# Routing in both FFN layers: payload splitting moved out of the expert choice, sigmoid maximum replaced by a minimum of 1+exp, and first-phase rank steps reordered

A Trainium2 kernel in raw Bass, reviewed for correctness before it was run.

## The reference

~~~python
import numpy as np
import jax
import jax.numpy as jnp
def _softmax(x, axis=-1):
    return jax.nn.softmax(x, axis=axis)
def _gelu(x):
    return jax.nn.gelu(x, approximate=True)
def _silu(x):
    return jax.nn.silu(x)
def _sigmoid(x):
    return jax.nn.sigmoid(x)
def _layernorm(x, axis=-1, eps=1e-05):
    m = jnp.mean(x, axis=axis, keepdims=True)
    v = jnp.var(x, axis=axis, keepdims=True)
    return (x - m) / jnp.sqrt(v + eps)
def _scatter_add(tgt, idx, src, axis=0):
    return tgt.at[idx].add(src)
def _segment_sum(src, seg, n):
    return jax.ops.segment_sum(src, seg, n)
kernel_name = 'mk_macaron_d1_jaxref_r8_7b8864'
def setup_inputs(seed: int=0):
    np.random.seed(seed)
    _w = jnp.asarray
    def _L0_attn_setup():
        import jax, jax.numpy as jnp
        import numpy as np
        B, S, E, H, G = (2, 256, 256, 16, 4)
        D = E // H
        key = jax.random.key(seed)
        ks = jax.random.split(key, 7)
        scale = 1.0 / np.sqrt(E)
        x = jax.random.normal(ks[0], (B, S, E), dtype=jnp.float32)
        Wq = jax.random.normal(ks[1], (H, E, D), dtype=jnp.float32) * scale
        bq = jax.random.normal(ks[2], (H, D), dtype=jnp.float32) * 0.02
        Wk = jax.random.normal(ks[3], (G, E, D), dtype=jnp.float32) * scale
        bk = jax.random.normal(ks[4], (G, D), dtype=jnp.float32) * 0.02
        Wv = jax.random.normal(ks[5], (G, E, D), dtype=jnp.float32) * scale
        bv = jax.random.normal(ks[6], (G, D), dtype=jnp.float32) * 0.02
        return {'x': x, 'Wq': Wq, 'bq': bq, 'Wk': Wk, 'bk': bk, 'Wv': Wv, 'bv': bv}
    _L0_attn_in = _L0_attn_setup()
    def _L0_ffn_setup():
        import jax, jax.numpy as jnp
        import numpy as np
        H, I, E = (256, 512, 8)
        B, S = (2, 256)
        key = jax.random.key(seed)
        ks = jax.random.split(key, 5)
        scale = 0.02
        return {'hidden_states': jax.random.normal(ks[0], (B, S, H), dtype=jnp.float32), 'router_w': jax.random.normal(ks[1], (H, E), dtype=jnp.float32) * scale, 'gate_w': jax.random.normal(ks[2], (E, H, I), dtype=jnp.float32) * scale, 'up_w': jax.random.normal(ks[3], (E, H, I), dtype=jnp.float32) * scale, 'down_w': jax.random.normal(ks[4], (E, I, H), dtype=jnp.float32) * scale}
    _L0_ffn_in = _L0_ffn_setup()
    _d = {'L0_attn_x': _L0_attn_in['x'], 'L0_attn_Wq': _L0_attn_in['Wq'], 'L0_attn_bq': _L0_attn_in['bq'], 'L0_attn_Wk': _L0_attn_in['Wk'], 'L0_attn_bk': _L0_attn_in['bk'], 'L0_attn_Wv': _L0_attn_in['Wv'], 'L0_attn_bv': _L0_attn_in['bv'], 'L0_ffn_router_w': _L0_ffn_in['router_w'], 'L0_ffn_gate_w': _L0_ffn_in['gate_w'], 'L0_ffn_up_w': _L0_ffn_in['up_w'], 'L0_ffn_down_w': _L0_ffn_in['down_w']}
    _x0 = _d['L0_attn_x']
    _d['L0_attn_x'] = jax.random.normal(jax.random.fold_in(jax.random.key(seed), 1), (8, 256, 256), dtype=_x0.dtype)
    del _x0
    return _d
def reference(L0_attn_x, L0_attn_Wq, L0_attn_bq, L0_attn_Wk, L0_attn_bk, L0_attn_Wv, L0_attn_bv, L0_ffn_router_w, L0_ffn_gate_w, L0_ffn_up_w, L0_ffn_down_w):
    def _L0_attn_ref(x, Wq, bq, Wk, bk, Wv, bv):
        import jax, jax.numpy as jnp
        import numpy as np
        B, S, E, H, G = (2, 256, 256, 16, 4)
        D = E // H
        h, e, d = Wq.shape
        g = Wk.shape[0]
        per = h // g
        s = x.shape[1]
        q = jnp.einsum('bse,hed->bhsd', x, Wq) + bq[None, :, None, :]
        kg = jnp.einsum('bse,ged->bgsd', x, Wk) + bk[None, :, None, :]
        vg = jnp.einsum('bse,ged->bgsd', x, Wv) + bv[None, :, None, :]
        k = jnp.repeat(kg, per, axis=1)
        v = jnp.repeat(vg, per, axis=1)
        scores = jnp.einsum('bhqd,bhkd->bhqk', q, k) * (1.0 / np.sqrt(d))
        causal = jnp.triu(jnp.ones((s, s), dtype=bool), k=1)
        scores = jnp.where(causal[None, None, :, :], -jnp.inf, scores)
        attn = jax.nn.softmax(scores, axis=-1)
        out = jnp.einsum('bhqk,bhkd->bhqd', attn, v)
        return out.transpose(0, 2, 1, 3).reshape(x.shape[0], s, h * d)
    def _L0_ffn_ref(hidden_states, router_w, gate_w, up_w, down_w):
        import jax, jax.numpy as jnp
        import numpy as np
        H, I, E = (256, 512, 8)
        B, S = (2, 256)
        hidden_shape = hidden_states.shape
        x = hidden_states.reshape(-1, hidden_shape[-1])
        route = jax.nn.sigmoid(x @ router_w)
        max_ind = jnp.argmax(route, axis=1)
        max_prob = jnp.take_along_axis(route, max_ind[:, None], axis=1)
        out = jnp.zeros_like(x)
        num_experts = gate_w.shape[0]
        for e in range(num_experts):
            mask = (max_ind == e)[:, None]
            h = jax.nn.silu(x @ gate_w[e]) * (x @ up_w[e])
            out = out + jnp.where(mask, h @ down_w[e], 0.0)
        out = out * max_prob
        return out.reshape(hidden_shape)
    x = L0_attn_x
    x = x + 0.5 * _L0_ffn_ref(_layernorm(x, axis=-1), L0_ffn_router_w, L0_ffn_gate_w, L0_ffn_up_w, L0_ffn_down_w)
    x = x + _L0_attn_ref(_layernorm(x, axis=-1), L0_attn_Wq, L0_attn_bq, L0_attn_Wk, L0_attn_bk, L0_attn_Wv, L0_attn_bv)
    x = x + 0.5 * _L0_ffn_ref(_layernorm(x, axis=-1), L0_ffn_router_w, L0_ffn_gate_w, L0_ffn_up_w, L0_ffn_down_w)
    return x
_drawn_inputs = setup_inputs
def setup_inputs(seed=0):
    import zlib
    import numpy as np
    out = dict(_drawn_inputs(seed))
    spreads = {}
    factors = {'L0_attn_bq': 8.0,
     'L0_attn_bk': 8.0,
     'L0_ffn_router_w': 4.376,
     'L0_ffn_gate_w': 4.08,
     'L0_ffn_up_w': 4.045,
     'L0_ffn_down_w': 4.043}
    for name, (base, spread) in spreads.items():
        noise = np.random.default_rng([zlib.crc32(name.encode()), seed]).standard_normal(out[name].shape)
        drawn = base * np.exp(spread * noise) if base else spread * noise
        out[name] = jnp.asarray(drawn.astype(out[name].dtype))
    for name, factor in factors.items():
        out[name] = (out[name] * factor).astype(out[name].dtype)
    return out
~~~

## The kernel before

This version passed the check below.

Parts that the change does not touch are left out, as marked.

~~~python
from contextlib import ExitStack
import concourse.bass as bass
import numpy as np
from concourse import mybir
F32 = mybir.dt.float32
BF16 = mybir.dt.bfloat16
I32 = mybir.dt.int32
ALU = mybir.AluOpType
ACT = mybir.ActivationFunctionType
AX = mybir.AxisListType
P = 128
B, S, H = 8, 256, 256
T = B * S
NT = T // P
C = H // P
TB = S // P
NE, I = 8, 512
IC = I // P
BA = 5
TA = TB * BA
NO = 14
SUB = 32
NQ = P // SUB
NP = 2 * NE + 1
MIX = 15
NSB = NE + NO
NS = 2 * NE + NO
WE = 3 * C * I
NH, NG, D = 16, 4, 16
HG = NH // NG
PAD = 2 * T
EPS = 1e-5
RSQRT_MAGIC = float(0x5F3759DF)
NEG = -1e30
Q_PART = (0, 0, 0, 2, 1, 1)
K_PART = (2, 1, 0, 0, 0, 1)
KROWS = len(Q_PART) * D
EARLY = 3
WARM = 10
WARM_ARM = 8
WARM_REST = 6
DOUBLE = 5
FIRST_HALF = 2 * NG
AHEAD = NG + 3
SCORES = 3 * NG + 3
WARM_FRONT = 7
WARM_WAIT = 12
PHASE_TILES = ((0, TA), (TA, NT))
NV = 11
XG, OB, QB, VB = NE, 4, 3, 4
FIRST_B = (6, 6)
FIRST = 5
STAGE = 8
SLOTS = 4
LOGIT_BANK = (3, 0, 0)
LOGIT_ROUNDS = ((0, 4), (4, 5), (5, 8))
SIDE = (0, 2)
SLOT_STEP = (5, 6)
FINAL = B - 1
NQV = 4
QW = 64
NQB = S // QW
LATE = NH // 4 * B - 8
PAIRS = NG // 2
LATE_PAIR = PAIRS * B - 3
CONST = {"ident": P, "desc": NE, "lower": NE * NE, "srow": NSB, "base": NE, "end": NE, "over": NE, "prow": 1, "pick": 2 * P // 4}
CONST_AT = dict(zip(CONST, np.cumsum([0] + list(CONST.values())[:-1]).tolist()))
CONST_N = sum(CONST.values())
CONSTB = {"identb": P, "before": P, "ones": P, "iota": P, "toks": NT * 2, "mask": 2 * P}
CONSTB_AT = dict(zip(CONSTB, np.cumsum([0] + list(CONSTB.values())[:-1]).tolist()))
CONSTB_N = sum(CONSTB.values())
# ... lines 72 to 89 left out
def constants():
# ... lines 91 to 116 left out
    put(b, CONSTB_AT, "mask", np.tile(np.where(half[None, :] > half[:, None], NEG, 0.0), (P // QW, 2 * P // QW)))
    return f, b
def macaron(nc, x, wq, bq, wkv, bk, bv, router, wall, constf, constb, onerow,
            out):
    with ExitStack() as ctx:
        def sb(name, shape, dt=F32):
            return ctx.enter_context(nc.sbuf_tensor(name, shape, dt))
        def sem(name):
            return ctx.enter_context(nc.semaphore(name))
        def dram(name, shape, dt=F32):
            return nc.dram_tensor(name, shape, dt).ap()
# ... lines 128 to 130 left out
        W = sb("W", [P, NE * WE])
# ... lines 132 to 174 left out
        J = sb("J", [P, NT, NSB], BF16)
        R1 = sb("R1", [P, NT, P], BF16)
        JV = sb("JV", [P, 2 * 3 * S], BF16)
# ... lines 178 to 222 left out
        V = sb("V", [P, VB, TB, NG, 2 * D])
# ... lines 224 to 229 left out
        OT = sb("OT", [P, 4, S])
# ... lines 231 to 235 left out
        bank = [ctx.enter_context(nc.psum_tensor(f"bank{i}", [P, 512], F32)) for i in range(8)]
        bankm = bank[6][:, 0:P].bitcast(BF16)
        def cst(name):
            return cf[:, CONST_AT[name]:CONST_AT[name] + CONST[name]]
        def cstb(name):
            return cb[:, CONSTB_AT[name]:CONSTB_AT[name] + CONSTB[name]]
        ident, identb = cst("ident"), cstb("identb")
# ... lines 243 to 326 left out
        LN_GROUPS = (((0, BA), (BA, B)), ((0, 1), (1, 2), (2, 5)))
# ... lines 328 to 335 left out
        def ln_stats(k, i, seen):
            t0, t1 = tiles(k, i)
            nc.vector.wait_ge(dve, seen[0])
            for t in range(t0, t1):
                nc.vector.bn_aggr(mv[:, t, :], bn[:, t, :]).then_inc(dve, 1)
            seen[0] += t1 - t0
            nc.vector.wait_ge(dve, seen[0])
# ... lines 343 to 345 left out
        def link(ins, seen):
            seen[0] += 1
            ins.then_inc(dve, 1)
            nc.vector.wait_ge(dve, seen[0])
        def mark(ins, seen):
            seen[0] += 1
            ins.then_inc(dve, 1)
# ... lines 353 to 421 left out
        def round_guess(b, eng, count, seen):
            eng.wait_ge(s_st[2], aggregated(b))
            v = of_round(ve[:], b)
            eng.tensor_scalar(v, of_round(mv[:, :, 1], b), EPS, None, ALU.add).then_inc(count, 1)
            seen[0] += 1
            eng.wait_ge(count, seen[0])
# ... lines 428 to 431 left out
        def round_last(seen):
            round_stats(FINAL, seen)
            round_guess(FINAL, nc.vector, dve, seen)
            newton_dve(of_round(ve[:], FINAL), of_round(rsf, FINAL), of_round(nw[:], FINAL), s_rs[2], seen)
        def round_newton(b, seen, steps=range(3)):
            if 0 in steps:
                round_guess(b, nc.gpsimd, pool, seen)
            newton(of_round(ve[:], b), of_round(rsf, b), of_round(nw[:], b), s_rs[2], seen, steps)
        def round_stats(b, seen):
            round_stats_done(b, seen)
            round_aggr(b, seen)
        def ln_apply(b, eng=nc.vector, which=range(TB)):
            done, n = (s_rs[1], 1 + (b >= 1) + (b >= 2)) if b < 5 else (s_rs[2], b - 4)
            eng.wait_ge(done, n)
            if b >= 2:
                eng.wait_ge(s_xp[1], b - 1)
                eng.wait_ge(s_xn, TB * b)
            for i in which:
                t = TB * b + i
                eng.tensor_scalar(xn[:, b % 2, i, :], xt[:, t, :], mv[:, t, 0:1], rsf[:, t:t + 1],
                                  ALU.subtract, ALU.mult).then_inc(s_xn, 1)
        def ln_transpose(k, b, ps):
            if k == 0:
# ... lines 455 to 477 left out
        def centre_dve():
            v = nc.vector
            v.wait_ge(s_wc, 1)
            v.tensor_tensor(wrc[:], wr[:], bank[5][:, 0:NE].unsqueeze(1).to_broadcast([P, C, NE]),
                            ALU.subtract).then_inc(s_wc, 1)
            v.wait_ge(s_wc, 2)
            v.wait_ge(s_const, 1)
# ... lines 485 to 548 left out
        def logits_copy(b, ps):
            a = nc.scalar
            a.wait_ge(s_lp[1], b + 1)
            a.copy(lg[:, TB * b:TB * b + TB], ps[:, 0:TB * NE].rearrange("p (t e) -> p t e", e=NE)).then_inc(s_ls, 1)
        def route_scale(l, phase):
            v = nc.vector
            t0, t1 = PHASE_TILES[phase]
            if l == 0:
                v.wait_ge(s_lp[0], 2 + phase)
                v.wait_ge(s_rs[0], phase + 1)
                raw = bank[(4, 3)[phase]][:, t0 * NE:t1 * NE].rearrange("p (t e) -> p t e", e=NE)
            else:
                v.wait_ge(s_ls, t1 // TB)
                v.wait_ge(s_rs[2], (t1 // TB + 1, FINAL)[phase])
                raw = lg[:, t0:t1]
            v.tensor_tensor(sg[:, t0:t1], raw, rsf[:, t0:t1].unsqueeze(2).to_broadcast([P, t1 - t0, NE]),
                            ALU.mult).then_inc(s_sg[l], 1)
        def route_exp(l, phase):
            a = nc.scalar
            t0, t1 = PHASE_TILES[phase]
            a.wait_ge(s_sg[l], phase + 1)
            a.activation(sg[:, t0:t1], sg[:, t0:t1], ACT.Exp, scale=-1.0).then_inc(s_ex[l], 1)
        def rows_written(eng, phase):
            if phase == 0:
                eng.wait_ge(s_rowa, 16 * BA)
            else:
                eng.wait_ge(s_rowb, 16 * (B - BA))
        def write_rows(eng, b):
            eng.wait_ge(a_x3, PAIRS * (b + 1))
            eng.dma_start(rows[S * b:S * b + S, :].rearrange("(t p) f -> p t f", p=P),
                          xt[:, TB * b:TB * b + TB, :]).then_inc(s_rowa if b < BA else s_rowb, 16)
        def route_choice(l, phase, seen, parts=(0, 1, 2)):
            v = nc.vector
            t0, t1 = PHASE_TILES[phase]
            n = t1 - t0
            sgt, eqt, pmt, payt, prt, valst = (a[:, t0:t1] for a in (sg, eq, pm, pay, pr, vals))
            mxt = payt[:, :, 0]
            desc = cst("desc").unsqueeze(1).to_broadcast([P, n, NE])
            if 0 in parts:
                mark(v.tensor_copy(payt[:, :, 1], mv[:, t0:t1, 0]), seen)
                mark(v.tensor_copy(payt[:, :, 2], rsf[:, t0:t1]), seen)
                v.wait_ge(s_ex[l], phase + 1)
                link(v.tensor_scalar(sgt, sgt, 1.0, None, ALU.add), seen)
                link(v.reciprocal(sgt, sgt), seen)
                link(v.tensor_reduce(mxt, sgt, AX.X, ALU.max), seen)
            if 1 in parts:
                link(v.tensor_tensor(eqt, sgt, mxt.unsqueeze(2).to_broadcast([P, n, NE]), ALU.is_equal), seen)
                link(v.tensor_tensor(eqt, eqt, desc, ALU.mult), seen)
                link(v.tensor_reduce(pmt, eqt, AX.X, ALU.max), seen)
                v.tensor_tensor(oh[:, t0:t1], desc, pmt.unsqueeze(2).to_broadcast([P, n, NE]),
                                ALU.is_equal).then_inc(s_oh[l], 1)
            if 2 in parts:
                mark(v.tensor_copy(valst[:, :, 0:2], cstb("toks").rearrange("p (t k) -> p t k", k=2)[:, t0:t1]), seen)
                link(v.tensor_copy(valst[:, :, 2:5], payt), seen)
                link(v.tensor_tensor(prt, payt, valst[:, :, 2:5], ALU.subtract), seen)
                link(v.tensor_copy(valst[:, :, 5:8], prt), seen)
                mark(v.tensor_tensor(valst[:, :, 8:11], prt, valst[:, :, 5:8], ALU.subtract), seen)
        def first_values(l, seen):
            v = nc.vector
            v.wait_ge(dve, seen[0])
            v.wait_ge(s_oh[l], 1)
            v.tensor_tensor(V1, oh[:, 0:TA].unsqueeze(2).to_broadcast([P, TA, NV, NE]),
                            vals[:, 0:TA].unsqueeze(3).to_broadcast([P, TA, NV, NE]), ALU.mult).then_inc(s_ja[l], 1)
        def first_ranks(l, seen, ranks):
            v = nc.vector
            v.wait_ge(s_ra[l], 1)
            link(v.tensor_tensor(rg[:, 0:TA], ranks[:, 0:TA * NE].rearrange("p (t e) -> p t e", e=NE),
                                 oh[:, 0:TA], ALU.mult), seen)
            link(v.tensor_reduce(pa[:], rg[:, 0:TA], AX.X, ALU.max), seen)
            mark(v.tensor_copy(rk[:, 0:TA], ranks[:, 0:TA * NE].rearrange("p (t e) -> p t e", e=NE)), seen)
            h = TA // 2
            for t in (0, h):
                v.tensor_tensor(R1[:, t:t + h, :], cstb("iota").unsqueeze(1).to_broadcast([P, h, P]),
                                pa[:, t:t + h].unsqueeze(2).to_broadcast([P, h, P]),
                                ALU.is_equal).then_inc(s_ja[l], 1)
        def slots(l, phase, seen, ps):
            v = nc.vector
            j0, n = ((0, NE), (NE, NSB))[phase]
            done = (s_ia, s_ib)[phase][l]
            v.wait_ge((s_sa, s_sb)[phase][l], 1)
            link(v.tensor_copy(sl[:, :, 0:n], ps[:, 0:NV * n].rearrange("p (k j) -> p k j", k=NV)), seen)
            link(v.scalar_tensor_tensor(out=tf[:, 0:n], in0=sl[:, 0, 0:n], scalar=float(PAD), in1=sl[:, 1, 0:n],
                                        op0=ALU.add, op1=ALU.add), seen)
            v.tensor_scalar(gidx[:, j0:j0 + n], tf[:, 0:n], float((TA * P, T)[phase] - 1), None,
                            ALU.min).then_inc(done, 1)
            v.tensor_copy(sidx[:, j0:j0 + n], tf[:, 0:n]).then_inc(done, 1)
            msj = ms[:, :, j0:j0 + n]
            link(v.tensor_tensor(msj, sl[:, 2:5, 0:n], sl[:, 5:8, 0:n], ALU.add), seen)
            link(v.tensor_tensor(msj, msj, sl[:, 8:11, 0:n], ALU.add), seen)
            if phase == 0:
                mark(v.tensor_copy(na[:, 0, :], ps[:, NV * NE:NV * NE + NE]), seen)
            link(v.tensor_scalar(msj[:, 0], msj[:, 0], 0.5, None, ALU.mult), seen)
        def rest_places(l, seen, ranks):
            v = nc.vector
            v.wait_ge(s_nb[l], 1)
            v.wait_ge(dve, seen[0])
            mark(v.tensor_tensor(na[:, 1, :], ranks[:, P + NE:P + 2 * NE], na[:, 0, :], ALU.add), seen)
            mark(v.tensor_tensor(rk[:, TA:NT], ranks[:, TA * NE:P].rearrange("p (t e) -> p t e", e=NE),
                                 na[:, 0, :].unsqueeze(1).to_broadcast([P, NT - TA, NE]), ALU.add), seen)
            link(v.tensor_scalar(bt[:, 3, :], na[:, 0, :], float(P), None, ALU.min), seen)
            link(v.tensor_tensor(rem[:, 0, :], na[:, 1, :], bt[:, 3, :], ALU.subtract), seen)
            mark(v.tensor_tensor(bt[:, 2, :], cst("base"), bt[:, 3, :], ALU.subtract), seen)
            lower = cst("lower").rearrange("p (e f) -> p e f", e=NE)
            link(v.tensor_scalar(no[:], rem[:, 0, :], float(P), float(SUB - 1 - P), ALU.max, ALU.add), seen)
            link(v.tensor_scalar(no[:], no[:], SUB.bit_length() - 1, None, ALU.arith_shift_right), seen)
            link(v.tensor_tensor(lw[:], no[:].unsqueeze(1).to_broadcast([P, NE, NE]), lower, ALU.mult), seen)
            link(v.tensor_reduce(bt[:, 0, :], lw[:], AX.X, ALU.add), seen)
            link(v.tensor_tensor(bt[:, 1, :], bt[:, 0, :], no[:], ALU.add), seen)
            mark(v.scalar_tensor_tensor(out=bt[:, 3, :], in0=bt[:, 0, :], scalar=float(SUB), in1=cst("over"),
                                        op0=ALU.mult, op1=ALU.add), seen)
            mark(v.tensor_scalar(bt[:, 4, :], bt[:, 0, :], float(NQ), None, ALU.min), seen)
            link(v.tensor_scalar(bt[:, 5, :], bt[:, 1, :], float(NQ), None, ALU.min), seen)
            link(v.tensor_tensor(bt[:, 5, :], bt[:, 5, :], bt[:, 4, :], ALU.subtract), seen)
            link(v.scalar_tensor_tensor(out=rem[:, 1, :], in0=bt[:, 5, :], scalar=-float(SUB), in1=rem[:, 0, :],
                                        op0=ALU.mult, op1=ALU.add), seen)
            link(v.tensor_scalar(tl[:], rem[:, 1, :], float(P), -1.0, ALU.max, ALU.add), seen)
            link(v.tensor_scalar(tl[:], tl[:], P.bit_length() - 1, None, ALU.arith_shift_right), seen)
            mark(v.scalar_tensor_tensor(out=bt[:, 6, :], in0=bt[:, 5, :], scalar=float(SUB), in1=cst("end"),
                                        op0=ALU.mult, op1=ALU.add), seen)
            mark(v.tensor_tensor(bt[:, 7, :], bt[:, 5, :], bt[:, 0, :], ALU.add), seen)
            link(v.tensor_tensor(lw[:], tl[:].unsqueeze(1).to_broadcast([P, NE, NE]), lower, ALU.mult), seen)
            mark(v.tensor_scalar(bt[:, 7, :], bt[:, 7, :], -float(SUB), float(P), ALU.mult, ALU.add), seen)
            link(v.tensor_reduce(bt[:, 8, :], lw[:], AX.X, ALU.add), seen)
            mark(v.tensor_tensor(bt[:, 4, :], bt[:, 8, :], tl[:], ALU.add), seen)
            link(v.scalar_tensor_tensor(out=bt[:, 7, :], in0=bt[:, 8, :], scalar=float(P), in1=bt[:, 7, :],
                                        op0=ALU.mult, op1=ALU.add), seen)
        def rest_positions(l, seen):
            v = nc.vector
            def by_expert(a):
                return a.unsqueeze(1).to_broadcast([P, NT, NE])
            link(v.tensor_tensor(rk[:], rk[:], by_expert(bt[:, 2, :]), ALU.add), seen)
            link(v.tensor_tensor(rg[:], rk[:], by_expert(cst("end")), ALU.is_ge), seen)
            mark(v.tensor_tensor(sg[:], rk[:], by_expert(bt[:, 6, :]), ALU.is_ge), seen)
            link(v.tensor_tensor(rg[:], rg[:], by_expert(bt[:, 3, :]), ALU.mult), seen)
            link(v.tensor_tensor(rg[:], rg[:], rk[:], ALU.add), seen)
            link(v.tensor_tensor(sg[:], sg[:], by_expert(bt[:, 7, :]), ALU.mult), seen)
            link(v.tensor_tensor(rg[:], rg[:], sg[:], ALU.add), seen)
            link(v.tensor_tensor(rg[:], rg[:], oh[:], ALU.mult), seen)
            mark(v.tensor_scalar(gone[:], pa[:], float(P), -float(P * NS), ALU.is_lt, ALU.mult), seen)
            link(v.tensor_reduce(pos[:], rg[:], AX.X, ALU.add), seen)
            link(v.tensor_tensor(pos[:, 0:TA], pos[:, 0:TA], gone[:], ALU.add), seen)
            link(v.tensor_copy(ip[:, 0, :], pos[:]), seen)
            mark(v.tensor_scalar(ip[:, 1, :], ip[:, 0, :], P.bit_length() - 1, None, ALU.arith_shift_right), seen)
            link(v.tensor_scalar(ip[:, 2, :], ip[:, 0, :], P - 1, None, ALU.bitwise_and), seen)
            mark(v.tensor_copy(jt[:], ip[:, 1, :]), seen)
            link(v.tensor_copy(rb[:], ip[:, 2, :]), seen)
        def rest_onehots(l):
            v = nc.vector
            v.tensor_tensor(J[:], jt[:].unsqueeze(2).to_broadcast([P, NT, NSB]),
                            cst("srow")[:, 0:NSB].unsqueeze(1).to_broadcast([P, NT, NSB]),
                            ALU.is_equal).then_inc(s_jj[l], 1)
            h = NT // 2
            for t in (0, h):
                v.tensor_tensor(R1[:, t:t + h, :], cstb("iota").unsqueeze(1).to_broadcast([P, h, P]),
                                rb[:, t:t + h].unsqueeze(2).to_broadcast([P, h, P]),
                                ALU.is_equal).then_inc(s_jb[l], 1)
        def rest_values(l, quarters):
            v = nc.vector
            v.wait_ge(s_jj[l], 1)
            h = NT // NQV
            for t in (h * i for i in quarters):
                v.tensor_tensor(J1[:, t:t + h], J[:, t:t + h].unsqueeze(2).to_broadcast([P, h, NV, NSB]),
                                vals[:, t:t + h].unsqueeze(3).to_broadcast([P, h, NV, NSB]),
                                ALU.mult).then_inc(s_jb[l], 1)
        def rest_experts(l, seen):
            v = nc.vector
            link(v.tensor_tensor(eq4[:], bt[:, 1, :].unsqueeze(1).to_broadcast([P, NQ, NE]),
                                 cst("srow")[:, 0:NQ].unsqueeze(2).to_broadcast([P, NQ, NE]), ALU.is_le), seen)
            link(v.tensor_reduce(ef4[:, 0, :], eq4[:], AX.X, ALU.add), seen)
            link(v.tensor_scalar(ef4[:, 1, :], ef4[:, 0, :], float(NE - 1), float(P), ALU.min, ALU.mult), seen)
            v.tensor_scalar(widx[:], ef4[:, 1, :], cst("prow"), None, ALU.add).then_inc(s_us[l], 1)
            n = NO - 1
            link(v.tensor_tensor(eg[:], bt[0:1, 4, :].unsqueeze(1).to_broadcast([1, n, NE]),
                                 cst("srow")[0:1, 0:n].unsqueeze(2).to_broadcast([1, n, NE]), ALU.is_le), seen)
            link(v.tensor_reduce(ef[:, 0, :], eg[:], AX.X, ALU.add), seen)
            link(v.tensor_scalar(ef[:, 1, :], ef[:, 0, :], float(NE - 1), float(WE), ALU.min, ALU.mult), seen)
            v.tensor_copy(eoff[:, 0:n], ef[:, 1, :]).then_inc(s_us[l], 1)
            v.tensor_copy(eoff[:, n:n + 1], bt[0:1, 4, NE - 1:NE]).then_inc(s_us[l], 1)
        def warm(n=WARM, ps=bank[3]):
            for i in range(n):
                nc.tensor.matmul(ps[:], identb, cb[:, 0:4 * P], start=True, stop=True)
        def first_ranks_pe(l, ranks, counts):
            pe = nc.tensor
            pe.wait_ge(s_oh[l], 1)
            first_counts_pe(counts)
            n = TA * NE
            o2 = oh[:].rearrange("p t e -> p (t e)")[:, 0:n]
            pe.matmul(ranks[:, 0:n], cstb("before"), o2, start=True, stop=False)
            for s in range(1, TA):
                last = pe.matmul(ranks[:, s * NE:n], cstb("ones"), o2[:, 0:n - s * NE],
                                 start=False, stop=(s == TA - 1))
            last.then_inc(s_ra[l], 1)
        def first_counts_pe(ps):
            for t in range(TA):
                nc.tensor.matmul(ps[:, NV * NE:NV * NE + NE], cstb("ones"), oh[:, t, :],
                                 start=(t == 0), stop=(t == TA - 1))
        def first_slots_pe(l, ps):
# ... lines 746 to 753 left out
            last.then_inc(s_sa[l], 1)
        def rest_ranks_pe(l, ranks):
            pe = nc.tensor
            pe.wait_ge(s_oh[l], 2)
            n = (NT - TA) * NE
            o2 = oh[:].rearrange("p t e -> p (t e)")[:, TA * NE:]
            pe.matmul(ranks[:, TA * NE:P], cstb("before"), o2, start=True, stop=False)
            for s in range(1, NT - TA):
                pe.matmul(ranks[:, TA * NE + s * NE:P], cstb("ones"), o2[:, 0:n - s * NE],
                          start=False, stop=(s == NT - TA - 1))
            for t in range(TA, NT):
                last = pe.matmul(ranks[:, P + NE:P + 2 * NE], cstb("ones"), oh[:, t, :],
                                 start=(t == TA), stop=(t == NT - 1))
            last.then_inc(s_nb[l], 1)
# ... lines 768 to 1056 left out
        def normalise(l, n):
# ... lines 1058 to 1062 left out
            v.tensor_scalar(xs[:, n % 2, :], xg[:, n % XG, :], ms[:, 1, t:t + 1], ms[:, 2, t:t + 1],
                            ALU.subtract, ALU.mult).then_inc(f_xl[l], 1)
        def ffn_dve(l, seen):
            v = nc.vector
# ... lines 1067 to 1091 left out
                    return
                with v.If(used > n - NP):
                    hidden(n - 1)
                    finish(n - 2)
                    normalise(l, n)
                    if l == 0:
                        owners(n)
                    further(n + 1, used)
                with v.Else():
                    hidden(n - 1)
                    finish(n - 2)
                    finish(n - 1)
            ahead = SLOT_STEP[l]
            for j in range(NP):
                if l == 1 and j == 0:
                    normalise(l, 1)
                    round_last(seen)
                if l == 1 and j == 1:
                    route_scale(1, 1)
                if ahead < j < NP - 1:
                    normalise(l, j + 1)
                if l == 0 and j >= NP - 2:
                    owners(j)
                if j == NP - 1:
                    further(NP, tiles_over(v, l))
                    return
                hidden(j)
                if j < ahead:
                    normalise(l, j + 2)
                if l == 1 and j == 1:
                    route_choice(1, 1, seen)
                if j == SIDE[l]:
                    rest_places(l, seen, bank[7])
                first = l == 0 and 1 <= j <= 2
                if first:
                    finish(j - 1)
                if j == SIDE[l] + 1:
                    rest_positions(l, seen)
                if j == SIDE[l] + 2:
                    rest_onehots(l)
                    rest_values(l, (0,))
                if j == SIDE[l] + 3:
                    rest_values(l, (1,) if l == 0 else (1, 2, 3))
                if j == SLOT_STEP[l]:
                    slots(l, 1, seen, bank[4])
                if j == SLOT_STEP[l] + 1:
                    rest_experts(l, seen)
                if j >= 1 and not first:
                    finish(j - 1)
                if l == 0 and j == SIDE[l] + 3:
                    rest_values(l, (2, 3))
        def a_proj_q(b, ps=(bank[7], bank[7]), halves=(0, 1)):
            pe = nc.tensor
            if 0 in halves:
                pe.wait_ge(s_xs[1], b + 1)
            for m in halves:
                for c in range(C):
                    last = pe.matmul(ps[m][:, m * S:(m + 1) * S], wq_s[:, c, m * P:(m + 1) * P],
                                     xnT[:, b % 2, c, :], start=(c == 0), stop=(c == C - 1))
                last.then_inc(a_q, 1)
        def a_proj_kv(b, ps=bank[6]):
# ... lines 1153 to 1211 left out
        def a_split_v(b, ps=bank[6]):
            v = nc.vector
            v.wait_ge(a_vp, b + 1)
            v.tensor_tensor(V[:, b % VB, :, :, 0:D],
                            ps[:, S:S + TB * NG * D].rearrange("p (t g d) -> p t g d", t=TB, g=NG),
                            bv_s[:].rearrange("p (g d) -> p g d", g=NG).unsqueeze(1).to_broadcast([P, TB, NG, D]),
                            ALU.add).then_inc(a_v, 1)
        def a_split_dve2(b, v=nc.vector):
            a_rest_q(b, v)
            a_rest_k(b, v)
        def a_rest_q(b, v=nc.vector):
            v.wait_ge(a_qh, 2 * b + 1)
            if b >= 1:
                v.wait_ge(a_ql, 2 * b)
            v.tensor_tensor(qr[:], q32[:], qp[:, b % 2, 0], ALU.subtract).then_inc(a_qr, 1)
        def a_rest_k(b, v=nc.vector):
            v.wait_ge(a_qh, 2 * b + 2)
            v.tensor_tensor(kr[:], k32[:], kp[:, b % 2, 0], ALU.subtract).then_inc(a_qr, 1)
        def a_split_dve3(b, v=nc.vector):
            v.wait_ge(a_qm, 2 * b + 1)
            v.tensor_tensor(qp[:, b % 2, 2], qr[:], qp[:, b % 2, 1], ALU.subtract).then_inc(a_ql, 1)
            v.wait_ge(a_qm, 2 * b + 2)
            v.tensor_tensor(kp[:, b % 2, 2], kr[:], kp[:, b % 2, 1], ALU.subtract).then_inc(a_ql, 1)
        def a_stack_q(eng, b, part):
            r = b % QB
# ... lines 1237 to 1290 left out
        def a_max_dve(n):
# ... lines 1292 to 1297 left out
            if u == 2:
                v.tensor_reduce(out[:, :, 0], o[:, :, 2 * QW:3 * QW], AX.X, ALU.max)
            v.tensor_reduce(out[:, :, 3 - u], o[:, :, 0:(4 - u) * QW], AX.X, ALU.max).then_inc(a_am, 1)
        def a_neg_dve(b):
            v = nc.vector
# ... lines 1303 to 1400 left out
        def owners(n):
# ... lines 1402 to 1404 left out
            v.tensor_scalar(own[:, n % 2, 0:P], cstb("iota"), tok, None, ALU.is_equal)
            v.tensor_scalar(own[:, n % 2, P:S], cstb("iota"), float(P), tok, ALU.add, ALU.is_equal).then_inc(s_own, 1)
        def rest_pe(n, first):
            pe = nc.tensor
# ... lines 1409 to 1421 left out
        def attention_pe():
# ... lines 1423 to 1474 left out
            for n in range(NG * B):
# ... lines 1476 to 1480 left out
                if n >= 2 and n % 2 == 0:
                    pe.wait_ge(a_q32, min(b + (3, 4)[g > 0], B))
                    a_heads_pe(n // 2 - 1)
                if n + 1 < NG * B:
# ... lines 1485 to 1487 left out
                if g == 2 and b >= 1:
                    pe.wait_ge(a_ms, min(b + 2, B))
                    if b >= 2:
                        pe.wait_ge(s_ls, b - 1)
# ... lines 1492 to 1498 left out
                if g == 1:
                    if b >= 2:
                        pe.wait_ge(s_ls, b - 1)
                    pe.wait_ge(a_v, min(b + 4, B))
                    if b + 1 < B:
                        a_neg_pe(b + 1)
# ... lines 1505 to 1526 left out
        PRO_T = (bank[6], bank[0], bank[6], bank[0])
        PRO_Q = ((bank[7], bank[4]), (bank[1], bank[1]), (bank[7], bank[7]), (bank[1], bank[1]))
        PRO_KV = (bank[5], bank[2], bank[5], bank[7])
# ... lines 1530 to 1623 left out
        def _(a):
            a.dma_start(cf[:], constf).then_inc(s_cf, 16)
            a.dma_start(wr[:], router.rearrange("(c p) e -> p c e", p=P)).then_inc(s_wr, 16)
            a.dma_start(cb[:], constb).then_inc(s_cb, 16)
            for b in range(B):
                if b >= 2:
# ... lines 1630 to 1683 left out
                    logits_tiles_copy(b - 1, bank[6])
                if more:
                    a_exp(n + 1, 2)
                if n == LATE + 1:
                    route_exp(1, 0)
                if g == 2 and b >= 1:
                    ln_evacuate(2, b - 1, bank[6])
                    write_rows(a, b - 1)
                a_values_copy(n)
                if n == 0:
                    a_split_act3(3)
                if prep and g == 0:
                    a_split_act(b + 3)
                    a_vt_act(b + 3)
                if g == 3 and b >= 1:
                    logits_copy(b - 1, bank[6][:, S:])
                if g == 3 and b + 4 < B:
                    ln_evacuate(1, b + 4, bank[6])
            ffn_act(1)
        @block.vector
        def _(v):
            seen = [0]
            v.memset(R1[:, 0:4, :], 0.0).then_inc(s_zero, 1)
            v.memset(avg, 1.0 / H).then_inc(s_zero, 1)
            for t in range(*tiles(0, 0)):
                ln_sums(0, t, seen)
                if t == 1:
                    centre_dve()
            ln_stats(0, 0, seen)
            ln_newton(0, 0, seen, v)
            route_scale(0, 0)
            t0, t1 = tiles(0, 1)
            ln_sums(0, t0, seen)
            v.wait_ge(s_cb, 16)
            route_choice(0, 0, seen)
            first_values(0, seen)
            first_ranks(0, seen, bank[5])
            ln_sums(0, t0 + 1, seen)
            slots(0, 0, seen, bank[1])
            for t in range(t0 + 2, t1):
                ln_sums(0, t, seen)
            ln_stats(0, 1, seen)
            normalise(0, 0)
            ln_newton(0, 1, seen, v)
            normalise(0, 1)
            route_scale(0, 1)
            route_choice(0, 1, seen)
            ffn_dve(0, seen)
            rest_dve(seen)
            for t in range(*tiles(1, 0)):
                ln_sums(1, t, seen)
            ln_stats(1, 0, seen)
            ln_newton(1, 0, seen, v)
            ln_apply(0)
            for t in range(*tiles(1, 1)):
                ln_sums(1, t, seen)
            ln_stats(1, 1, seen)
            t0, t1 = tiles(1, 2)
            for t in range(t0, t1 - TB):
                ln_sums(1, t, seen)
            a_split_k(0, PRO_KV[0])
            a_rest_q(0)
            a_rest_k(0)
            a_split_dve3(0)
            ln_apply(1)
            for t in range(t1 - TB, t1):
                ln_sums(1, t, seen)
            ln_stats(1, 2, seen)
            v.wait_ge(s_const, 3)
            a_split_v(0, PRO_KV[0])
            ln_newton(1, 2, seen, v)
            ln_apply(2)
            a_split_k(1, PRO_KV[1])
            ln_apply(3)
            for n in range(3 * AHEAD):
                a_max_dve(n)
# ... lines 1760 to 1766 left out
            for n in range(NG * B):
# ... lines 1768 to 1773 left out
                    slots(1, 0, seen, bank[4][:, P:])
                for c in chunks(n, 0):
                    a_max_dve(c)
                if pair:
                    a_heads_sum(n // 2 - 1, seen)
                    a_heads_div(n // 2 - 1, seen)
                if g == (1 if b == B - 3 else 2) and 1 <= b < B - 2:
                    round_stats_done(b, seen)
                if g == 1 and prep:
                    a_split_v(b + 3)
                if pair:
                    a_heads_add(n // 2 - 1, seen)
                for c in chunks(n, 1):
                    a_max_dve(c)
                if g == (1 if b == B - 3 else 2) and b < B - 2:
                    round_aggr(b, seen)
                if g == 1 and prep:
                    a_split_dve2(b + 3)
                if g == 1 and b + 1 < B:
                    a_neg_copy(b + 1)
                for c in chunks(n, 2):
                    a_max_dve(c)
                if g == 0 and b + 1 < B:
                    a_neg_dve(b + 1)
                if g == 0 and b + 5 < B:
                    round_stats_next(b, seen)
                if n == LATE:
                    route_scale(1, 0)
                    round_stats(B - 2, seen)
                if n == LATE + 1:
                    route_choice(1, 0, seen, (0, 1))
                if n == LATE + 2:
                    route_choice(1, 0, seen, (2,))
                    first_values(1, seen)
                if n == LATE + 3:
                    first_ranks(1, seen, bank[4])
            normalise(1, 0)
            a_heads_sum(PAIRS * B - 1, seen)
            a_heads_div(PAIRS * B - 1, seen)
            a_heads_add(PAIRS * B - 1, seen)
            ffn_dve(1, seen)
        @block.tensor
        def _(pe):
            pe.wait_ge(s_zero, 1)
            for i in range(WARM_FRONT):
                pe.matmul(bank[3][:], R1[:, 0, :], R1[:, 0:4, :].rearrange("p t r -> p (t r)"), start=True, stop=True)
            pe.wait_ge(s_cf, 16)
            for b in range(B):
                if b >= 2:
                    pe.wait_ge(s_xs[0], b - 1)
                ln_transpose(0, b, bank[6 + b % 2])
                if b == 0:
                    centre_pe()
                elif b == BA + 1:
                    logits_pick(1)
                    logits_first(b - 1)
                else:
                    logits_first(b - 1)
                if b == BA:
                    logits_pick(0)
                if b == BA + 1:
                    pe.wait_ge(s_cb, 16)
                    first_ranks_pe(0, bank[5], bank[1])
                if b == B - 1:
# ... lines 1838 to 1843 left out
def kernel(**inputs):
# ... lines 1845 to 1866 left out
    args = [nc.dram_tensor(n, v.shape, mybir.dt.from_np(v.dtype), kind="ExternalInput").ap()
            for n, v in arrays.items()]
    out = nc.dram_tensor("out", (T, H), F32, kind="ExternalOutput").ap()
# ... lines 1870 to 1873 left out
~~~

## The change

The change shortens the vector engine's chain from router logits to the one-hot tables. The token ids, mean and reciprocal deviation are split into bf16 parts in a new `route_payload`, which runs before the exponentials are needed. The expert is chosen from the smallest `1 + exp(-x)`, so only one reciprocal per token remains, and it is taken after the one-hot is out. In `first_ranks` the copy of the ranks into `rk` is placed behind the `R1` one-hots that the tensor engine waits for.

~~~diff
--- before.py
+++ after.py
@@ -576,34 +576,44 @@
         def write_rows(eng, b):
             eng.wait_ge(a_x3, PAIRS * (b + 1))
             eng.dma_start(rows[S * b:S * b + S, :].rearrange("(t p) f -> p t f", p=P),
                           xt[:, TB * b:TB * b + TB, :]).then_inc(s_rowa if b < BA else s_rowb, 16)
+        def route_payload(l, phase, seen):
+            v = nc.vector
+            t0, t1 = PHASE_TILES[phase]
+            payt, prt, valst = (a[:, t0:t1] for a in (pay, pr, vals))
+            if l == 0:
+                v.wait_ge(s_rs[0], phase + 1)
+            mark(v.tensor_copy(valst[:, :, 0:2], cstb("toks").rearrange("p (t k) -> p t k", k=2)[:, t0:t1]), seen)
+            mark(v.tensor_copy(payt[:, :, 1], mv[:, t0:t1, 0]), seen)
+            link(v.tensor_copy(payt[:, :, 2], rsf[:, t0:t1]), seen)
+            link(v.tensor_copy(valst[:, :, 3:5], payt[:, :, 1:3]), seen)
+            link(v.tensor_tensor(prt[:, :, 1:3], payt[:, :, 1:3], valst[:, :, 3:5], ALU.subtract), seen)
+            link(v.tensor_copy(valst[:, :, 6:8], prt[:, :, 1:3]), seen)
+            mark(v.tensor_tensor(valst[:, :, 9:11], prt[:, :, 1:3], valst[:, :, 6:8], ALU.subtract), seen)
         def route_choice(l, phase, seen, parts=(0, 1, 2)):
             v = nc.vector
             t0, t1 = PHASE_TILES[phase]
             n = t1 - t0
             sgt, eqt, pmt, payt, prt, valst = (a[:, t0:t1] for a in (sg, eq, pm, pay, pr, vals))
-            mxt = payt[:, :, 0]
+            least = prt[:, :, 0]
             desc = cst("desc").unsqueeze(1).to_broadcast([P, n, NE])
             if 0 in parts:
-                mark(v.tensor_copy(payt[:, :, 1], mv[:, t0:t1, 0]), seen)
-                mark(v.tensor_copy(payt[:, :, 2], rsf[:, t0:t1]), seen)
                 v.wait_ge(s_ex[l], phase + 1)
                 link(v.tensor_scalar(sgt, sgt, 1.0, None, ALU.add), seen)
-                link(v.reciprocal(sgt, sgt), seen)
-                link(v.tensor_reduce(mxt, sgt, AX.X, ALU.max), seen)
+                link(v.tensor_reduce(least, sgt, AX.X, ALU.min), seen)
             if 1 in parts:
-                link(v.tensor_tensor(eqt, sgt, mxt.unsqueeze(2).to_broadcast([P, n, NE]), ALU.is_equal), seen)
+                link(v.tensor_tensor(eqt, sgt, least.unsqueeze(2).to_broadcast([P, n, NE]), ALU.is_equal), seen)
                 link(v.tensor_tensor(eqt, eqt, desc, ALU.mult), seen)
                 link(v.tensor_reduce(pmt, eqt, AX.X, ALU.max), seen)
                 v.tensor_tensor(oh[:, t0:t1], desc, pmt.unsqueeze(2).to_broadcast([P, n, NE]),
                                 ALU.is_equal).then_inc(s_oh[l], 1)
             if 2 in parts:
-                mark(v.tensor_copy(valst[:, :, 0:2], cstb("toks").rearrange("p (t k) -> p t k", k=2)[:, t0:t1]), seen)
-                link(v.tensor_copy(valst[:, :, 2:5], payt), seen)
-                link(v.tensor_tensor(prt, payt, valst[:, :, 2:5], ALU.subtract), seen)
-                link(v.tensor_copy(valst[:, :, 5:8], prt), seen)
-                mark(v.tensor_tensor(valst[:, :, 8:11], prt, valst[:, :, 5:8], ALU.subtract), seen)
+                link(v.reciprocal(payt[:, :, 0], least), seen)
+                link(v.tensor_copy(valst[:, :, 2], payt[:, :, 0]), seen)
+                link(v.tensor_tensor(least, payt[:, :, 0], valst[:, :, 2], ALU.subtract), seen)
+                link(v.tensor_copy(valst[:, :, 5], least), seen)
+                mark(v.tensor_tensor(valst[:, :, 8], least, valst[:, :, 5], ALU.subtract), seen)
         def first_values(l, seen):
             v = nc.vector
             v.wait_ge(dve, seen[0])
             v.wait_ge(s_oh[l], 1)
@@ -614,14 +624,14 @@
             v.wait_ge(s_ra[l], 1)
             link(v.tensor_tensor(rg[:, 0:TA], ranks[:, 0:TA * NE].rearrange("p (t e) -> p t e", e=NE),
                                  oh[:, 0:TA], ALU.mult), seen)
             link(v.tensor_reduce(pa[:], rg[:, 0:TA], AX.X, ALU.max), seen)
-            mark(v.tensor_copy(rk[:, 0:TA], ranks[:, 0:TA * NE].rearrange("p (t e) -> p t e", e=NE)), seen)
             h = TA // 2
             for t in (0, h):
                 v.tensor_tensor(R1[:, t:t + h, :], cstb("iota").unsqueeze(1).to_broadcast([P, h, P]),
                                 pa[:, t:t + h].unsqueeze(2).to_broadcast([P, h, P]),
                                 ALU.is_equal).then_inc(s_ja[l], 1)
+            mark(v.tensor_copy(rk[:, 0:TA], ranks[:, 0:TA * NE].rearrange("p (t e) -> p t e", e=NE)), seen)
         def slots(l, phase, seen, ps):
             v = nc.vector
             j0, n = ((0, NE), (NE, NSB))[phase]
             done = (s_ia, s_ib)[phase][l]
@@ -1118,8 +1128,9 @@
                 hidden(j)
                 if j < ahead:
                     normalise(l, j + 2)
                 if l == 1 and j == 1:
+                    route_payload(1, 1, seen)
                     route_choice(1, 1, seen)
                 if j == SIDE[l]:
                     rest_places(l, seen, bank[7])
                 first = l == 0 and 1 <= j <= 2
@@ -1710,12 +1721,13 @@
                 if t == 1:
                     centre_dve()
             ln_stats(0, 0, seen)
             ln_newton(0, 0, seen, v)
+            v.wait_ge(s_cb, 16)
+            route_payload(0, 0, seen)
             route_scale(0, 0)
             t0, t1 = tiles(0, 1)
             ln_sums(0, t0, seen)
-            v.wait_ge(s_cb, 16)
             route_choice(0, 0, seen)
             first_values(0, seen)
             first_ranks(0, seen, bank[5])
             ln_sums(0, t0 + 1, seen)
@@ -1725,8 +1737,9 @@
             ln_stats(0, 1, seen)
             normalise(0, 0)
             ln_newton(0, 1, seen, v)
             normalise(0, 1)
+            route_payload(0, 1, seen)
             route_scale(0, 1)
             route_choice(0, 1, seen)
             ffn_dve(0, seen)
             rest_dve(seen)
@@ -1800,8 +1813,9 @@
                 if n == LATE:
                     route_scale(1, 0)
                     round_stats(B - 2, seen)
                 if n == LATE + 1:
+                    route_payload(1, 0, seen)
                     route_choice(1, 0, seen, (0, 1))
                 if n == LATE + 2:
                     route_choice(1, 0, seen, (2,))
                     first_values(1, seen)
~~~

## The check

The check is the build for the chip, then a run in the instruction-level simulator with its race detector on. The run must end, and the outputs must be finite and agree with the reference within bounds. The ways it can end:

A. it passes
B. a data race: two accesses to the same memory (SBUF, PSUM or DRAM) that nothing orders, a PSUM bank conflict among them
C. a semaphore race: a wait that different increments can meet, or an increment or clear that is not ordered with a wait and can change what the wait sees
D. deadlock or hang: instructions wait on each other for ever, whether the build finds the cycle, the simulator stops, or the run times out
E. NaN or inf turns up in an output or on the way
F. wrong values: finite, but they differ from the reference by more than the check allows
G. a read of memory that was never written or still holds another tile's data, or an access out of bounds
H. the build refuses the kernel: no space, an operand or instruction that the hardware rules do not allow, or a check of the builder such as low-precision accumulation
I. the chip stops the program with an error

## The review, before the run

**Least trusted: the moved `rk` copy in `first_ranks`.** It reads `ranks[:, 0:TA * NE]`, which is PSUM, on the vector engine.
- Before the change it stood ahead of both `R1` writes. The in-order vector queue finished it before the last `.then_inc(s_ja[l], 1)`.
- `s_ja[l]` reaches 3 from V1 and two `R1` halves. It is the signal that `V1` and `R1`, the operands of `first_slots_pe`, are ready.
- Now the copy follows the third increment. Its only signal is `mark`, an increment of `dve`, which in the code shown only the vector engine waits on.

Layer 0:
- Ranks are in `bank[5]` and slots in `bank[1]`, so the slot matmuls touch another bank.
- Later FFN work needs gathered rows and `normalise`. Both follow `slots(0, 0, ...)`, whose first `link` waits for the `rk` mark. This looks safe.

Layer 1:
- The calls are `first_ranks(1, seen, bank[4])` and `slots(1, 0, seen, bank[4][:, P:])`. Ranks occupy columns 0–79 and slot sums columns 128–215 of the same 2 KiB bank, on all 128 partitions.
- Once `s_ja[1]` is 3, the tensor engine may write slot sums into bank 4 while the vector engine still reads bank 4 for `rk`.
- The columns are disjoint, but the Trainium skill's "PSUM — Partial Sum Buffer" says two engines on one bank and quadrant collide whatever the address, and that ordering must be by bank.
- The later `wait_ge(s_sa...)` in `slots` orders the vector engine after the tensor engine, which is the wrong direction.

Another edge could close this only if the tensor engine waits for a later vector result before `first_slots_pe(1, ...)`.
- `first_ranks` runs at n = LATE + 3 = 27.
- If `AHEAD` = 7 is the lead of the score maxima, they are finished by about n = 24.
- The next vector work for heads is at n = 28, and the next `a_heads_pe` that could depend on it is at n = 30.
- The slot matmuls are wanted before that so the gather can start. The call site is not shown, so this remains a probability.

**`route_payload` ordering.**
- The two marks and the `link` on `payt[:, :, 2]` make the engine wait for all three copies. Each later dependent step is a `link`.
- The final mark on `valst[:, :, 9:11]` is covered by `wait_ge(dve, seen[0])` in `first_values` and `rest_places`. Safe.

**`rsf` and `mv`.**
- Layer 0 waits `s_rs[0] >= phase + 1`.
- Layer 1 has no wait of its own, but `route_scale(1, phase)` precedes it on the vector engine and has already waited on `s_rs[2]` (6, then 7). The old copies stood at the same places. Safe.

**`cb`.** `wait_ge(s_cb, 16)` moves ahead of the first `toks` read. Its DMA is issued unconditionally at the start of the scalar queue, so there is no deadlock.

**Reuse of `prt[:, :, 0]` as `least`.**
- The payload uses only columns 1:3.
- The equality compare ends in a `link` before part 2 overwrites `least`, and the reciprocal is linked before the subtraction. Safe.

**`vals`, `pay`, `pr` across layers.** Layer 0's last readers are far behind, and phases use tiles 0–9 and 10–15 separately. All eleven `vals` columns are written: 0:2, 2, 3:5, 5, 6:8, 8, 9:11. No read of unwritten data.

**`rk` consumers.** `slots` and `rest_places` wait for the full `dve` count before `rest_positions` reads `rk`. Safe.

**Counts.** Payload plus choice now adds 17 to `dve` instead of 13, and each goes through `mark` or `link`, so `seen` stays in step. `s_oh`, `s_ja` and `s_sg` totals are unchanged.

**Numerics.**
- The minimum of `1 + exp(-x)` picks the maximum sigmoid, and `desc` still breaks ties toward one expert.
- The reciprocal of the minimum equals the old maximum. Logits have a spread near 1.4, so overflow is not a concern.
- `sg` has no later reader that expects probabilities, since `rest_positions` overwrites it.

**Build.** Shapes match and the reduction output is strided as before. `ALU.min` in `tensor_reduce` is the only new form.

Chances: A 0.25, B 0.66, C 0.02, D 0.01, E 0.01, F 0.02, G 0.01, H 0.01, I 0.01.

Forecast: B.

## The result

The version failed with a data race.

~~~text
PsumBankConflict: PSUM bank conflict (core 0): PE WRITE(bank4) and the earlier DVE READ(bank4) both use PSUM bank 4, partitions 0-31, and nothing orders them: the earlier instruction is DVE instruction #551 and engine PE is only synchronized with DVE instructions through #549. Two engines may not access one 2048-byte PSUM bank within the same 32-partition quadrant at the same time, reads included and whether or not their bytes overlap (here partitions 0-127 on DVE and 0-127 on PE): the bank is one single-ported RAM per partition and the hardware does not arbitrate. On trn2 the NEFF runs to completion and NRT reports TRAINIUM_NC_ERROR_TYPE_PSUM_COLLISION (NRT_EXEC_COMPLETED_WITH_ERR, code 1004), a colliding read can return corrupted data and a colliding Activation or DVE write is mostly dropped; measured for every pairing of a PE write, an Activation read or write and a DVE read or write in one block, clean across quadrants and across banks. Order the two with a semaphore wait, or put them on different banks. (neuron-cc's scheduler fences such pairs, in a pass concourse does not run; Tile serializes the accesses to each PSUM bank.)
Prior Instruction I-4230 : DVE TensorCopy out=[dt.float32@rk_set:[[128, 128], [1, 80]]] in=[dt.float32@bank4_set:[[512, 128], [1, 80]]]  update:S[dve]++1
Current Instruction I-7122 :  PE Matmult wait:S[s_ja1]>=2 out=[dt.float32@bank4_set+128:[[512, 128], [1, 88]]] in=[dt.bfloat16@JV_set:[[1536, 128], [1, 88]], dt.bfloat16@R1_set:[[2048, 128], [1, 128]]] start_tensor_calc=True stop_tensor_calc=False tile_size=(128, 128) tile_position=(0, 0) 
~~~

## The repair

A later version passed the same check. Against the failing version:

~~~diff
--- before.py
+++ after.py
@@ -619,24 +619,27 @@
             v.wait_ge(s_oh[l], 1)
             v.tensor_tensor(V1, oh[:, 0:TA].unsqueeze(2).to_broadcast([P, TA, NV, NE]),
                             vals[:, 0:TA].unsqueeze(3).to_broadcast([P, TA, NV, NE]), ALU.mult).then_inc(s_ja[l], 1)
         def first_ranks(l, seen, ranks):
             v = nc.vector
             v.wait_ge(s_ra[l], 1)
             link(v.tensor_tensor(rg[:, 0:TA], ranks[:, 0:TA * NE].rearrange("p (t e) -> p t e", e=NE),
                                  oh[:, 0:TA], ALU.mult), seen)
             link(v.tensor_reduce(pa[:], rg[:, 0:TA], AX.X, ALU.max), seen)
+            if l == 1:
+                mark(v.tensor_copy(rk[:, 0:TA], ranks[:, 0:TA * NE].rearrange("p (t e) -> p t e", e=NE)), seen)
             h = TA // 2
             for t in (0, h):
                 v.tensor_tensor(R1[:, t:t + h, :], cstb("iota").unsqueeze(1).to_broadcast([P, h, P]),
                                 pa[:, t:t + h].unsqueeze(2).to_broadcast([P, h, P]),
                                 ALU.is_equal).then_inc(s_ja[l], 1)
-            mark(v.tensor_copy(rk[:, 0:TA], ranks[:, 0:TA * NE].rearrange("p (t e) -> p t e", e=NE)), seen)
+            if l == 0:
+                mark(v.tensor_copy(rk[:, 0:TA], ranks[:, 0:TA * NE].rearrange("p (t e) -> p t e", e=NE)), seen)
         def slots(l, phase, seen, ps):
             v = nc.vector
             j0, n = ((0, NE), (NE, NSB))[phase]
             done = (s_ia, s_ib)[phase][l]
             v.wait_ge((s_sa, s_sb)[phase][l], 1)
             link(v.tensor_copy(sl[:, :, 0:n], ps[:, 0:NV * n].rearrange("p (k j) -> p k j", k=NV)), seen)
             link(v.scalar_tensor_tensor(out=tf[:, 0:n], in0=sl[:, 0, 0:n], scalar=float(PAD), in1=sl[:, 1, 0:n],
                                         op0=ALU.add, op1=ALU.add), seen)
             v.tensor_scalar(gidx[:, j0:j0 + n], tf[:, 0:n], float((TA * P, T)[phase] - 1), None,
~~~

## Which parts matter

Each of these was run through the same check:

- only the part of the repair at lines 628 to 628 (from `h = TA // 2`) of the failing version: failed with a data race ("RaceCondition: Single-core race (core 0) / WRITE(rk) without proper synchronization with prior op WRITE(rk) which is DVE instruction #549, but this WRITE is only synchronized with DVE instructions through #548. / Prior Instruction I-4228 : DVE TensorCopy wait:S[dve]>=247 out=[dt.float32@rk_set:[[128, 128], [1, 80]]] in=[dt.float32@bank4_set:[[512, 128], [1, 80]]]  update:S[dve]++1")

## Why

**The fault.** The change moved one line in `first_ranks`, which serves both layers. The copy `mark(v.tensor_copy(rk[:, 0:TA], ranks[:, 0:TA * NE]...), seen)` now stands after the loop that writes the two halves of `R1`. That copy reads PSUM through `ranks`.

In layer 1 the calls are `first_ranks(1, seen, bank[4])` and `slots(1, 0, seen, bank[4][:, P:])`. Ranks fill columns 0–79 of bank 4 (TA * NE = 10 * 8 = 80). The slot sums start at column 128 and are 88 wide (NV * NE = 11 * 8). The columns are disjoint, but both lie in one 2 KiB bank and span all 128 partitions.

**Order of events.** `V1` raises `s_ja[1]` to 1 and the two `R1` halves raise it to 2 and 3. The message shows the slot matmul waiting on `S[s_ja1]>=2`, so the first half of `R1` releases it.
- The message puts PE's knowledge of DVE at #549 and the copy at #551.
- This fits #549 as the first half, #550 as the second and #551 as the copy.
- Even a wait for 3 would reach only #550.

The copy's only increment goes to `dve`, and the message confirms that PE holds nothing past #549. The wait on `s_sa` in `slots` makes the vector engine follow the tensor engine, which is the wrong direction. The PE write and the DVE read of bank 4 are therefore unordered.

Before the change the copy was ahead of both `R1` writes. The `s_ja[1]` increment to 2 that the tensor engine waits for comes from the first `R1` half, which then stood later than the copy in the same in-order queue.

**The repair.** It has two parts, both in `first_ranks`:
- `if l == 1:` with the copy ahead of `h = TA // 2` restores the old order for layer 1.
- `if l == 0:` around the late copy removes it from layer 1 and keeps it for layer 0.

This is a real cure. The bank read is again queued before the instruction whose completion releases PE. It is the ordering that passed in the version before.

The run of parts shows that the early copy alone does not suffice. With the late copy unguarded, layer 1 writes `rk` twice. The second write has no wait on the first: #549 is the inserted copy, and the second is synchronised only through #548. That run stopped on this write-write race and so does not show the bank conflict. By the code the late PSUM read is still there. The guard alone (not run) would leave layer 1 without its own `rk[:, 0:TA]`.

Layer 0 keeps the late copy and passes: its ranks are in `bank[5]` and its slot sums in `bank[1]`. The repair leaves `route_payload`, the minimum in place of the maximum and the later reciprocal untouched. They passed with it, so they have nothing to do with the fault.

**Not settled.** The body of `first_slots_pe` is left out. No run shows how long the read and the matmuls would overlap, or what values would result.

## On a chip

Yes, wherever the two accesses overlap in time: the Trainium skill's "PSUM — Partial Sum Buffer" page and the tool message say such a pair raises `PSUM_COLLISION` (status 1004), and that a colliding read can return wrong data. Here that data is `rk[:, 0:TA]`, which `rest_positions` uses to place rows. Whether the timing makes them overlap in this kernel was not run on a chip.

## The review in hindsight

The forecast and the cause were both right. The deciding step was to treat the moved copy as a PSUM read, look up the banks passed in each layer, and compare by bank instead of by column: "Ranks occupy columns 0–79 and slot sums columns 128–215 of the same 2 KiB bank". It also checked the direction of the later wait ("which is the wrong direction") and cleared layer 0 on its separate banks, which the repair bears out.

One detail was off. "Once `s_ja[1]` is 3, the tensor engine may write" sets the release one step late: the message shows the matmul waiting for 2. The matmul lines are left out, so this could not be read, and the verdict is the same for either value.

The 0.25 left for a pass rested on an ordering edge that could have stood in lines not shown, and the review said so.

## What to carry to other kernels

When an instruction is moved behind a semaphore increment, list every memory it reads as well as those it writes, because that increment no longer covers it. Compare PSUM accesses by bank and 32-partition quadrant: unordered accesses by two engines to one bank and quadrant conflict even at disjoint columns. Do this for every call site of a shared helper, since here the same order was sound with banks 5 and 1 and a conflict with bank 4 used twice. When moving a write back, remove it from its old place too, or the two writes can race with each other.
